# A change to a kernel

A Trainium2 kernel in raw Bass. Each change is traced through the code before it is run; then its result is given, and at the end why.

## The inputs

From the reference program:

~~~python
kernel_name = 'mk_adaln_d2_jaxref_r8_8c9f8e'
~~~

The reference program's inputs, by name, type and shape:

~~~text
L0_attn_x: float32 [8, 512, 128]
L0_attn_Wc_down: float32 [128, 64]
L0_attn_Wq_up: float32 [64, 128]
L0_attn_Wkv_up: float32 [64, 16]
L0_attn_Wc_proj: float32 [128, 128]
L0_ffn_Wr: float32 [128, 8]
L0_ffn_W1: float32 [8, 128, 512]
L0_ffn_b1: float32 [8, 512]
L0_ffn_W2: float32 [8, 512, 128]
L0_ffn_b2: float32 [8, 128]
L0_c: float32 [8, 128]
L0_wmod: float32 [128, 768]
L1_attn_W_qkv: float32 [128, 384]
L1_attn_ln_gamma: float32 [8]
L1_attn_ln_beta: float32 [8]
L1_attn_W_proj: float32 [128, 128]
L1_attn_b_proj: float32 [128]
L1_ffn_W_r: float32 [128, 128]
L1_ffn_W_k: float32 [128, 128]
L1_ffn_W_v: float32 [128, 128]
L1_ffn_mu_r: float32 [128]
L1_ffn_mu_k: float32 [128]
L1_c: float32 [8, 128]
L1_wmod: float32 [128, 768]
~~~

## The kernel

This version passes the check below. Parts that the changes do not touch are left out, as marked.

~~~python
from contextlib import ExitStack
import concourse.bass as bass
from concourse import mybir
F32 = mybir.dt.float32
BF16 = mybir.dt.bfloat16
I32 = mybir.dt.int32
ALU = mybir.AluOpType
ACT = mybir.ActivationFunctionType
AX_X = mybir.AxisListType.X
P = 128
NB, T, D = 8, 512, 128
NT = T // P
NTILE = NB * NT
NH, DH = 16, 8
LAT = 64
NE, DI = 8, 512
CAP = 1024
NC_DI = DI // P
NS = CAP // P
ROW = D + NE
EPS = 1e-5
BIG = 1.0e30
PARTS = 3
NPR = PARTS * PARTS * DH
KR = 96
KM = KR + PARTS
QB = 3
NSTEP = 10
STEPS = [(g, i) for g in range(NT) for i in range(g + 1)]
W1WIN = 64
DIGITS = 15
UNROLL = 5
NCH = 6
def max_groups():
    out = []
    for g in range(NT):
        per = 512 // (P * (g + 1))
        out += [(g, list(range(h, h + per))) for h in range(0, NH, per)]
    return out
GROUPS = max_groups()
NGRP = len(GROUPS)
HEAD_STEPS, BODY_STEPS = 1, 8
SLOTS = 4
def spread_groups():
    cost = [P * (g + 1) * len(hs) + 150 for g, hs in GROUPS]
    out = {(s, x): [] for s in range(NSTEP) for x in range(SLOTS)}
    n = (HEAD_STEPS + BODY_STEPS) * SLOTS
    acc = 0
    for k, c in enumerate(cost):
        s, x = divmod(min(int(acc / sum(cost) * n), n - 1), SLOTS)
        if s < HEAD_STEPS:
            out[NSTEP - HEAD_STEPS + s, x].append((2, k))
        else:
            out[s - HEAD_STEPS, x].append((1, k))
        acc += c
    return out
PLACES = spread_groups()
CHUNKS = [[k for x in range(SLOTS) for k in PLACES[s, x]] for s in range(NSTEP)]
class Shared:
    pass
class Misc:
    def __init__(self, order, banks):
        self.banks = banks
        self.index = {u: k for k, u in enumerate(order)}
    def __contains__(self, u):
        return u in self.index
    def bank(self, u):
        return self.index[u] % self.banks
    def full(self, u):
        return self.index[u] // self.banks + 1
MISC0 = {1: [("bc", -1)], 2: [("hT", 2)], 3: [("lat", 2)], 4: [("q", 2)], 5: [("k", 2)], 6: [("v", 2), ("h2", -2)],
         7: [("m", 1), ("lg", -2)], 8: [("pj", -1)]}
LEAD, TAIL = 2, 2
MIDDLE = 3
def misc_order(sched):
    return [(kind, n + o) for n in range(-LEAD, NB + TAIL) for s in range(NSTEP)
            for kind, o in sched.get(s, []) if 0 <= n + o < NB]
def build(nc, ins, out):
    ctx = ExitStack()
    with ctx:
        program(nc, ctx, ins, out)
def program(nc, ctx, ins, out, stop_after=None):
    def sb(name, shape, dt=F32):
        return ctx.enter_context(nc.sbuf_tensor(name, shape, dt))
    def sem(name):
        return ctx.enter_context(nc.semaphore(name))
    mid = ExitStack()
    a0 = ExitStack()
    def sbm(name, shape, dt=F32):
        return mid.enter_context(nc.sbuf_tensor(name, shape, dt))
    def sb0(name, shape, dt=F32):
        return a0.enter_context(nc.sbuf_tensor(name, shape, dt))
    def dram(name, shape, dt):
        return nc.dram_tensor(name, shape, dt, kind="Internal").ap()
    d_q = [dram(f"d_q{i}", [PARTS, DH, NH, T], BF16) for i in range(2)]
    d_k = [dram(f"d_k{i}", [PARTS, DH, T], BF16) for i in range(2)]
    d_m = [dram(f"d_m{i}", [PARTS, 64, P], BF16) for i in range(2)]
    d_y = [dram(f"d_y{i}", [4, DH + 1, 4, T], F32) for i in range(2)]
    d_r = [dram(f"d_r{i}", [NH, T], F32) for i in range(2)]
    d_tab = dram("d_tab", [NB * T, ROW], F32)
    d_acc = dram("d_acc", [NB * T, D], F32)
    bank = [a0.enter_context(nc.psum_tensor(f"bank{i}", [P, 512], F32)) for i in range(4)]
    ps_s = [a0.enter_context(nc.psum_tensor(f"ps_s{i}", [P, 1024], F32)) for i in range(2)]
    ps_mx, ps_y, ps_misc = bank[0:2], bank[2], bank[3]
    X = sb("X", [P, NTILE, D])
    ident = sb("ident", [P, P])
    identb = sb("identb", [P, P], BF16)
    maskT = sb("maskT", [P, P], BF16)
    neghalf = sb("neghalf", [P, NT])
    onehot = sb("onehot", [NB, NB, P])
    modT = sb("modT", [P, 2, NCH, NB])
    modR = sb("modR", [NB, 2, NCH * D])
    zrow = sb("zrow", [P, D])
    biti = sb("biti", [P, DIGITS, 3], I32)
    bitf = sb("bitf", [P, DIGITS])
    WT = sb("WT", [P, 3, D])
    GG = sb("GG", [P, NB, 3, D])
    WPG = sb("WPG", [P, NB, D])
    WVG = sb("WVG", [P, NB, D])
    BPG = sb("BPG", [P, NB, D])
    m1 = sb("m1", [P, 2])
    gmean = sb("gmean", [P, 2 * NH])
    w_qkv = sb("w_qkv", [P, 3 * D])
    w_proj = sb("w_proj", [P, D])
    b_proj = sb("b_proj", [P, D])
    w_cm = sb("w_cm", [P, 3, D])
    mu = sb("mu", [P, 2])
    gamma = sb("gamma", [P, 1])
    beta = sb("beta", [P, 1])
    SC = sbm("SC", [P, NE, NTILE])
    w1 = sbm("w1", [P, NE, DI])
    w2 = sbm("w2", [P, NE, NC_DI, D])
    b1T = sbm("b1T", [P, NE, NC_DI])
    cT = sb0("cT", [P, 2, NB])
    sT_e = sb0("sT_e", [P, 2, NB])
    siluT = sb0("siluT", [P, 2, NB])
    wmod = sb0("wmod", [P, 2, NCH * D])
    gtmp = sb0("gtmp", [NB, 2, 2, D])
    w_down = sb0("w_down", [P, LAT])
    w_q = sb0("w_q", [LAT, D])
    w_kv = sb0("w_kv", [LAT, 2 * DH])
    w_cp = sb0("w_cp", [P, D])
    w_r = sb0("w_r", [P, NE])
    Q = [sb0(f"Q{i}", [P, NH, T], BF16) for i in range(QB)]
    K = [sb0(f"K{i}", [P, T], BF16) for i in range(QB)]
    VE = [sb0(f"VE{i}", [P, NT, 32]) for i in range(QB)]
    PR = [sb0(f"PR{i}", [P, 4, 512]) for i in range(2)]
    MX = [sb0(f"MX{i}", [P, 64]) for i in range(2)]
    stat = sb0("stat", [P, NT, 6])
    mv = [sb0(f"mv{i}", [P, NT, 2]) for i in range(2)]
    ve = sb0("ve", [P, NT])
    rs = [sb0(f"rs{i}", [P, NT]) for i in range(2)]
    xn = sb0("xn", [P, NT, D])
    hT = sb0("hT", [P, T])
    latT = sb0("latT", [LAT, T])
    qs = sb0("qs", [P, PARTS, T], BF16)
    qr = sb0("qr", [P, T])
    ks = sb0("ks", [DH, PARTS, T], BF16)
    kr = sb0("kr", [DH, T])
    ms = sb0("ms", [64, PARTS, P], BF16)
    mr = sb0("mr", [64, P])
    ysb = [sb0(f"ysb{i}", [P, 512]) for i in range(2)]
    yt = sb0("yt", [P, T])
    lc = sb0("lc", [P, NH * T // P])
    rc = sb0("rc", [P, NH * T // P])
    rl = sb0("rl", [P, T])
    yn = sb0("yn", [P, T])
    wg = sb0("wg", [P, D])
    cbsb = [sb0(f"cbsb{i}", [P, 2, D]) for i in range(2)]
    stat2 = sb0("stat2", [P, NT, 6])
    mv2 = sb0("mv2", [P, NT, 2])
    ve2 = sb0("ve2", [P, NT])
    rs2 = sb0("rs2", [P, NT])
    xn2 = sb0("xn2", [P, NT, D])
    tab = sb0("tab", [P, NT, ROW])
    h2T = sb0("h2T", [P, T])
    lgm = sb0("lgm", [P, NT])
    lge = sb0("lge", [P, NT, NE])
    lgx = sb0("lgx", [P, NT, NE])
    lgs = sb0("lgs", [P, NT])
    lgr = sb0("lgr", [P, NT])
    s_x = [sem(f"x_loaded{b}") for b in range(NB)]
    s_w = sem("weights_loaded")
    s_lw = sem("late_weights_loaded")
    s_phase = sem("phase_done")
    s_cst, s_cst2 = sem("consts_cleared"), sem("consts_ready")
    s_mod_e, s_silu, s_modps, s_modR = sem("mod_exp"), sem("silu_ready"), sem("mod_ps_full"), sem("mod_rows_done")
    names = ["sT_full", "exp_done", "pv_done", "mx_full", "red_done", "misc_full", "misc_free",
             "mv_rdy", "rs_rdy", "xn_rdy", "q1_rdy", "q2_rdy", "q3_rdy", "k1_rdy", "k2_rdy", "k3_rdy",
             "m_rdy", "y_ev", "rc_rdy", "yn_rdy", "cb_rdy", "mv2_rdy", "rs2_rdy", "xn2_rdy", "h2_rdy", "lgx_rdy", "tab_rdy"]
    S = {n: sem("a0_" + n) for n in names}
    dnames = ["q_st0", "q_st1", "k_st0", "k_st1", "q_in0", "q_in1", "m_st", "m_in0", "m_in1", "y_st0", "y_st1",
              "yt_in", "lc_in", "r_st", "rl_in", "tab_st"]
    DS = {n: sem("a0_" + n) for n in dnames}
    s_act, s_dve, s_pool = sem("act_chain"), sem("dve_chain"), sem("pool_chain")
    weights = [
        (cT[:, 0, :], ins["L0_c"].rearrange("b d -> d b")), (cT[:, 1, :], ins["L1_c"].rearrange("b d -> d b")),
        (wmod[:, 0, :], ins["L0_wmod"]), (wmod[:, 1, :], ins["L1_wmod"]),
        (w_down[:, :], ins["L0_attn_Wc_down"]), (w_q[:, :], ins["L0_attn_Wq_up"]), (w_kv[:, :], ins["L0_attn_Wkv_up"]),
        (w_cp[:, :], ins["L0_attn_Wc_proj"]), (w_r[:, :], ins["L0_ffn_Wr"]),
    ]
    N_W = len(weights)
    def per_head(name):
        return bass.AP(ins[name].tensor, 0, [[0, NH], [1, DH], [1, 1]])
    late_weights = [
        (w_qkv[:, :], ins["L1_attn_W_qkv"]), (w_proj[:, :], ins["L1_attn_W_proj"]),
        (b_proj[:, :], bass.AP(ins["L1_attn_b_proj"].tensor, 0, [[0, P], [1, D]])),
        (w_cm[:, 0, :], ins["L1_ffn_W_r"]), (w_cm[:, 1, :], ins["L1_ffn_W_k"]), (w_cm[:, 2, :], ins["L1_ffn_W_v"]),
        (mu[:, 0:1], ins["L1_ffn_mu_r"].rearrange("(p o) -> p o", o=1)),
        (mu[:, 1:2], ins["L1_ffn_mu_k"].rearrange("(p o) -> p o", o=1)),
        (gamma[:, :], per_head("L1_attn_ln_gamma")), (beta[:, :], per_head("L1_attn_ln_beta")),
        (w1[:, :, :], ins["L0_ffn_W1"].rearrange("e d f -> d e f")),
        (b1T[:, :, :], ins["L0_ffn_b1"].rearrange("e (c p) -> p e c", p=P)),
    ] + [(w2[:, e, :, :], ins["L0_ffn_W2"][e].rearrange("(c p) d -> p c d", p=P)) for e in range(NE)]
    block = a0.enter_context(nc.Block())
    M0 = Misc(misc_order(MISC0), 1)
    chains = {}
    def link(eng, s, ins):
        chains[id(s)] = chains.get(id(s), 0) + 1
        ins.then_inc(s, 1)
        eng.wait_ge(s, chains[id(s)])
    def barrier(eng, k):
        eng.drain().then_inc(s_phase, 1)
        eng.wait_ge(s_phase, 5 * k)
    def bc(ap, shape):
        return ap.to_broadcast(shape)
    @block.tensor
    def _(pe):
        pe.wait_ge(s_w, 16 * N_W)
        pe.wait_ge(s_silu, 1)
        for l in range(2):
            for c in range(NCH):
                last = nc.tensor.matmul(ps_misc[:, (l * NCH + c) * NB:(l * NCH + c + 1) * NB],
                                        wmod[:, l, c * D:(c + 1) * D], siluT[:, l, :], start=True, stop=True)
        last.then_inc(s_modps, 1)
        for l in range(2):
            for h in range(2):
                last = nc.tensor.matmul(ps_s[l][0:NB, h * 512:h * 512 + 384], siluT[:, l, :],
                                        wmod[:, l, h * 384:(h + 1) * 384], start=True, stop=True)
        last.then_inc(s_modps, 1)
        barrier(pe, 1)
        def acquire(u):
            if M0.index[u] >= 1:
                pe.wait_ge(S["misc_free"], M0.index[u])
        def scores_T(b, s, half):
            g, i = STEPS[s]
            if b == 0 and s == 0 and half == 0:
                pe.wait_ge(s_modR, 2)
            if s == 0 and half == 0:
                pe.wait_ge(DS[f"m_in{b % 2}"], 48 * (b // 2 + 1))
            t2 = 2 * (NSTEP * b + s) + half
            if t2 >= 2:
                pe.wait_ge(S["exp_done"], t2 - 1)
            for hh in range(2):
                hg = 2 * half + hh
                last = nc.tensor.matmul(ps_s[half][:, 512 * hh:512 * hh + 512], K[b % QB][0:KM, P * i:P * i + P],
                                        Q[b % QB][0:KM, 4 * hg:4 * hg + 4, P * g:P * g + P],
                                        start=True, stop=(i < g))
            if i == g:
                for hh in range(2):
                    last = nc.tensor.matmul(ps_s[half][:, 512 * hh:512 * hh + 512], maskT[:, :],
                                            bc(identb[:, :].unsqueeze(1), [P, 4, P]), start=False, stop=True)
            last.then_inc(S["sT_full"], 1)
        def values(t, part):
            b, s = divmod(t, NSTEP)
            g, i = STEPS[s]
            if part == 1:
                return
            pe.wait_ge(S["exp_done"], 2 * t + 2)
            if s == 0:
                pe.wait_ge(S["misc_free"], M0.full(("v", b)))
            if i == 0 and NT * b + g >= 1:
                pe.wait_ge(S["y_ev"], NT * b + g)
            for j in range(4):
                last = nc.tensor.matmul(ps_y[32 * j:32 * j + 32, :], VE[b % QB][:, i, :], PR[t % 2][:, j, :],
                                        start=(i == 0), stop=(i == g), tile_position=(0, 32 * j))
            last.then_inc(S["pv_done"], 1)
        def maxima(n, groups):
            for o, k in groups:
                b = n + o
                if not 0 <= b < NB:
                    continue
                g, hs = GROUPS[k]
                G = NGRP * b + k
                w = P * (g + 1)
                if k == 0:
                    pe.wait_ge(DS[f"q_in{b % 2}"], 64 * (b // 2 + 1))
                if G >= 2:
                    pe.wait_ge(S["red_done"], G - 1)
                for x, h in enumerate(hs):
                    nc.tensor.matmul(ps_mx[G % 2][:, x * w:(x + 1) * w], Q[b % QB][0:KR, h, P * g:P * g + P],
                                     K[b % QB][0:KR, 0:w], start=(x == 0), stop=False, skip_group_check=True)
                diag = ps_mx[G % 2][:, 0:len(hs) * w].rearrange("p (x w) -> p x w", w=w)[:, :, w - P:w]
                nc.tensor.matmul(diag, identb[:, :], bc(maskT[:, :].unsqueeze(1), [P, len(hs), P]),
                                 start=False, stop=True, skip_group_check=True).then_inc(S["mx_full"], 1)
        def misc(kind, b):
            acquire((kind, b))
            m = ps_misc
            if kind == "hT":
                pe.wait_ge(S["xn_rdy"], b + 1)
                for i in range(NT):
                    last = nc.tensor.transpose(m[:, P * i:P * i + P], xn[:, i, :], ident[:, :])
            elif kind == "lat":
                last = nc.tensor.matmul(m[0:LAT, :], w_down[:, :], hT[:, :], start=True, stop=True)
            elif kind == "q":
                last = nc.tensor.matmul(m[:, :], w_q[:, :], latT[:, :], start=True, stop=True)
            elif kind == "k":
                last = nc.tensor.matmul(m[0:DH, :], w_kv[:, 0:DH], latT[:, :], start=True, stop=True)
            elif kind == "v":
                for i in range(NT):
                    last = nc.tensor.matmul(m[:, DH * i:DH * i + DH], latT[:, P * i:P * i + P], w_kv[:, DH:2 * DH],
                                            start=True, stop=True)
            elif kind == "m":
                pe.wait_ge(S["red_done"], NGRP * (b + 1))
                last = nc.tensor.transpose(m[0:64, 0:P], MX[b % 2][:, :], ident[:, :])
            elif kind == "bc":
                pe.wait_ge(s_modR, 2)
                last = nc.tensor.matmul(m[:, 0:384], onehot[:, b, :], modR[:, 0, 2 * D:5 * D], start=True, stop=True)
            elif kind == "pj":
                pe.wait_ge(S["yn_rdy"], b + 1)
                for i in range(NT):
                    last = nc.tensor.matmul(m[:, P * i:P * i + P], yn[:, P * i:P * i + P], wg[:, :],
                                            start=True, stop=True)
            elif kind == "h2":
                pe.wait_ge(S["h2_rdy"], b + 1)
                for i in range(NT):
                    last = nc.tensor.transpose(m[:, P * i:P * i + P], tab[:, i, 0:D], ident[:, :])
            elif kind == "lg":
                for i in range(NT):
                    last = nc.tensor.matmul(m[:, NE * i:NE * i + NE], h2T[:, P * i:P * i + P], w_r[:, :],
                                            start=True, stop=True)
            last.then_inc(S["misc_full"], 1)
        for n in range(-LEAD, NB + TAIL):
            for s in range(NSTEP):
                t = NSTEP * n + s - 1
                for x in range(SLOTS):
                    if x < 2 and 0 <= n < NB:
                        scores_T(n, s, x)
                    if x >= 2 and 0 <= t < NSTEP * NB:
                        values(t, x - 2)
                    maxima(n, PLACES[s, x])
                    if x == MIDDLE:
                        uses = [u for u in MISC0.get(s, []) if (u[0], n + u[1]) in M0]
                        for kind, o in uses[:1]:
                            misc(kind, n + o)
                for kind, o in uses[1:]:
                    misc(kind, n + o)
        barrier(pe, 2)
    @block.scalar
    def _(act):
        act.wait_ge(s_w, 16 * N_W)
        nc.scalar.activation(sT_e[:, :, :], cT[:, :, :], ACT.Exp, scale=-1.0).then_inc(s_mod_e, 1)
        barrier(act, 1)
        def full(u):
            act.wait_ge(S["misc_full"], M0.full(u))
        def misc(kind, b):
            m = ps_misc
            if kind == "hT":
                full((kind, b))
                nc.scalar.activation(hT[:, :], m[:, :], ACT.Identity, bias=modT[:, 0, 0, b:b + 1],
                                     scale=modT[:, 0, 1, b:b + 1]).then_inc(S["misc_free"], 1)
            elif kind == "lat":
                full((kind, b))
                nc.scalar.activation(latT[:, :], m[0:LAT, :], ACT.Copy).then_inc(S["misc_free"], 1)
            elif kind == "q":
                full((kind, b))
                if b >= 1:
                    act.wait_ge(DS[f"q_st{(b - 1) % 2}"], 16 * PARTS * ((b - 1) // 2 + 1))
                nc.scalar.activation(qs[:, 0, :], m[:, :], ACT.Copy).then_inc(S["q1_rdy"], 1)
            elif kind == "k":
                full((kind, b))
                if b >= 1:
                    act.wait_ge(DS[f"k_st{(b - 1) % 2}"], 16 * ((b - 1) // 2 + 1))
                nc.scalar.activation(ks[:, 0, :], m[0:DH, :], ACT.Copy).then_inc(S["k1_rdy"], 1)
            elif kind == "bc":
                full((kind, b))
                if b >= 2:
                    act.wait_ge(S["h2_rdy"], b - 1)
                nc.scalar.activation(cbsb[b % 2][:, :, :], m[:, D:3 * D].rearrange("p (a d) -> p a d", a=2),
                                     ACT.Copy).then_inc(S["cb_rdy"], 1)
            elif kind == "h2":
                full((kind, b))
                nc.scalar.activation(h2T[:, :], m[:, :], ACT.Copy).then_inc(S["misc_free"], 1)
        def y_out(Y):
            b, g = divmod(Y, NT)
            act.wait_ge(S["pv_done"], NSTEP * b + STEPS.index((g, g)) + 1)
            if Y >= 2:
                act.wait_ge(DS[f"y_st{Y % 2}"], 64 * (Y // 2))
            nc.scalar.activation(ysb[Y % 2][:, :], ps_y[:, :], ACT.Copy).then_inc(S["y_ev"], 1)
        for n in range(-LEAD, NB + TAIL):
            for s in range(NSTEP):
                t = NSTEP * n + s
                if 0 <= n < NB:
                    for half in range(2):
                        act.wait_ge(S["sT_full"], 2 * t + half + 1)
                        if t >= 2:
                            act.wait_ge(S["pv_done"], t - 1)
                        nc.scalar.activation(PR[t % 2][:, 2 * half:2 * half + 2, :],
                                             ps_s[half][:, :].rearrange("p (a f) -> p a f", a=2), ACT.Exp,
                                             scale=DH ** -0.5).then_inc(S["exp_done"], 1)
                if 0 <= t - 1 < NSTEP * NB:
                    b, ps = divmod(t - 1, NSTEP)
                    g, i = STEPS[ps]
                    if g == i:
                        y_out(NT * b + g)
                for kind, o in MISC0.get(s, []):
                    if (kind, n + o) in M0:
                        misc(kind, n + o)
                if s == 8 and 0 <= n - 2 < NB:
                    b = n - 2
                    act.wait_ge(S["misc_free"], M0.full(("lg", b)))
                    nc.scalar.activation(lgx[:, :, :], lge[:, :, :], ACT.Exp).then_inc(S["lgx_rdy"], 1)
        barrier(act, 2)
    @block.vector
    def _(dve):
        def lk(ins):
            link(dve, s_dve, ins)
        nc.vector.memset(neghalf[:, :], -0.5)
        nc.vector.memset(zrow[:, :], 0.0)
        for v in VE:
            nc.vector.memset(v[:, :, :], 0.0)
        lk(nc.vector.memset(K[0][:, :].bitcast(F32), 0.0))
        for k in K[1:]:
            lk(nc.vector.memset(k[:, :].bitcast(F32), 0.0))
        for v in VE:
            nc.vector.memset(v[:, :, DH:DH + 1], 1.0)
        for k in K:
            lk(nc.vector.memset(k[KR:KM, :], -1.0))
        dve.wait_ge(s_mod_e, 1)
        lk(nc.vector.tensor_scalar_add(sT_e[:, :, :], sT_e[:, :, :], 1.0))
        lk(nc.vector.reciprocal(siluT[:, :, :], sT_e[:, :, :]))
        nc.vector.tensor_tensor(siluT[:, :, :], siluT[:, :, :], cT[:, :, :], ALU.mult).then_inc(s_silu, 1)
        dve.wait_ge(s_modps, 1)
        lk(nc.vector.tensor_copy(modT[:, :, :, :].rearrange("p l c b -> p (l c b)"), ps_misc[:, 0:2 * NCH * NB]))
        for c in (1, 4):
            lk(nc.vector.tensor_scalar_add(modT[:, :, c, :], modT[:, :, c, :], 1.0))
        barrier(dve, 1)
        dve.wait_ge(s_modps, 2)
        for l in range(2):
            lk(nc.vector.tensor_copy(modR[:, l, :].rearrange("b (h f) -> b h f", h=2),
                                     ps_s[l][0:NB, :].rearrange("b (h f) -> b h f", h=2)[:, :, 0:384]))
        gates = modR[:, :, :].rearrange("b l (h r) -> b l h r", h=2)[:, :, :, 2 * D:3 * D]
        for l in range(2):
            lk(nc.vector.tensor_scalar(gtmp[:, l, :, :], gates[:, l, :, :], 0.0, 2.0, ALU.is_ge, ALU.mult))
            lk(nc.vector.scalar_tensor_tensor(gates[:, l, :, :], gtmp[:, l, :, :], -1.0, gates[:, l, :, :],
                                              ALU.add, ALU.mult))
            lk(nc.vector.tensor_scalar(gates[:, l, :, :], gates[:, l, :, :], 0.25, None, ALU.max))
            lk(nc.vector.scalar_tensor_tensor(gates[:, l, :, :], gtmp[:, l, :, :], -1.0, gates[:, l, :, :],
                                              ALU.add, ALU.mult))
            nc.vector.tensor_scalar_add(modR[:, l, 4 * D:5 * D], modR[:, l, 4 * D:5 * D], 1.0).then_inc(s_modR, 1)
        def full(u):
            dve.wait_ge(S["misc_full"], M0.full(u))
        def free(u):
            dve.wait_ge(S["misc_free"], M0.full(u))
        def norm_stats(src, st, m_, rdy):
            for i in range(NT):
                last = nc.vector.bn_stats(st[:, i, :], src[:, i, :])
            lk(last)
            for i in range(NT):
                last = nc.vector.bn_aggr(m_[:, i, :], st[:, i, :])
            last.then_inc(rdy, 1)
        def misc(kind, b):
            m = ps_misc
            if kind == "q":
                dve.wait_ge(S["q1_rdy"], b + 1)
                if b >= 1:
                    dve.wait_ge(S["q3_rdy"], b)
                nc.vector.tensor_tensor(qr[:, :], m[:, :], qs[:, 0, :], ALU.subtract).then_inc(S["misc_free"], 1)
                free((kind, b))
                nc.vector.tensor_copy(qs[:, 1, :], qr[:, :]).then_inc(S["q2_rdy"], 1)
            elif kind == "k":
                dve.wait_ge(S["k1_rdy"], b + 1)
                if b >= 1:
                    dve.wait_ge(S["k3_rdy"], b)
                nc.vector.tensor_tensor(kr[:, :], m[0:DH, :], ks[:, 0, :], ALU.subtract).then_inc(S["misc_free"], 1)
                free((kind, b))
                nc.vector.tensor_copy(ks[:, 1, :], kr[:, :]).then_inc(S["k2_rdy"], 1)
            elif kind == "v":
                full((kind, b))
                nc.vector.tensor_copy(VE[b % QB][:, :, 0:DH],
                                      m[:, 0:NT * DH].rearrange("p (i d) -> p i d", d=DH)).then_inc(S["misc_free"], 1)
            elif kind == "m":
                full((kind, b))
                if b >= 1:
                    dve.wait_ge(DS["m_st"], 16 * b)
                lk(nc.vector.tensor_copy(ms[:, 0, :], m[0:64, 0:P]))
                nc.vector.tensor_tensor(mr[:, :], m[0:64, 0:P], ms[:, 0, :], ALU.subtract).then_inc(S["misc_free"], 1)
                free((kind, b))
                lk(nc.vector.tensor_copy(ms[:, 1, :], mr[:, :]))
                nc.vector.tensor_tensor(ms[:, 2, :], mr[:, :], ms[:, 1, :], ALU.subtract).then_inc(S["m_rdy"], 1)
            elif kind == "bc":
                dve.wait_ge(S["cb_rdy"], b + 1)
                nc.vector.tensor_tensor(wg[:, :], m[:, 0:D], w_cp[:, :], ALU.mult).then_inc(S["misc_free"], 1)
            elif kind == "pj":
                full((kind, b))
                nc.vector.tensor_tensor(X[:, NT * b:NT * b + NT, :], X[:, NT * b:NT * b + NT, :],
                                        m[:, :].rearrange("p (i d) -> p i d", i=NT), ALU.add).then_inc(S["misc_free"], 1)
            elif kind == "lg":
                full((kind, b))
                lg = m[:, 0:NT * NE].rearrange("p (i e) -> p i e", i=NT)
                lk(nc.vector.tensor_reduce(lgm[:, :], lg, AX_X, ALU.max))
                if b >= 1:
                    dve.wait_ge(S["lgx_rdy"], b)
                nc.vector.tensor_tensor(lge[:, :, :], lg, bc(lgm[:, :].unsqueeze(2), [P, NT, NE]),
                                        ALU.subtract).then_inc(S["misc_free"], 1)
        for n in range(-LEAD, NB + TAIL):
            for s in range(NSTEP):
                for o, k in CHUNKS[s]:
                    b = n + o
                    if 0 <= b < NB:
                        g, hs = GROUPS[k]
                        G = NGRP * b + k
                        w = P * (g + 1)
                        dve.wait_ge(S["mx_full"], G + 1)
                        if k == 0 and b >= 2:
                            dve.wait_ge(S["misc_full"], M0.full(("m", b - 2)))
                        c = NH * g + hs[0]
                        nc.vector.tensor_reduce(MX[b % 2][:, c:c + len(hs)],
                                                ps_mx[G % 2][:, 0:len(hs) * w].rearrange("p (x w) -> p x w", w=w),
                                                AX_X, ALU.max).then_inc(S["red_done"], 1)
                b = n + 2
                if 0 <= b < NB and s == 0:
                    dve.wait_ge(s_x[b], 16)
                    norm_stats(X[:, NT * b:NT * b + NT, :], stat, mv[b % 2], S["mv_rdy"])
                b = n - 2
                if 0 <= b < NB and s == 0:
                    dve.wait_ge(S["misc_free"], M0.full(("pj", b)))
                    if b >= 1:
                        dve.wait_ge(S["xn2_rdy"], b)
                    norm_stats(X[:, NT * b:NT * b + NT, :], stat2, mv2, S["mv2_rdy"])
                b = n - 1
                if 0 <= b < NB and s == 3:
                    dve.wait_ge(DS["lc_in"], 16 * (b + 1))
                    if b >= 1:
                        dve.wait_ge(DS["r_st"], 16 * b)
                    nc.vector.reciprocal(rc[:, :], lc[:, :]).then_inc(S["rc_rdy"], 1)
                for kind, o in MISC0.get(s, []):
                    if (kind, n + o) in M0:
                        misc(kind, n + o)
                b = n - 2
                if 0 <= b < NB and s == 9:
                    dve.wait_ge(S["lgx_rdy"], b + 1)
                    lk(nc.vector.tensor_reduce(lgs[:, :], lgx[:, :, :], AX_X, ALU.add))
                    lk(nc.vector.reciprocal(lgr[:, :], lgs[:, :]))
                    if b >= 1:
                        dve.wait_ge(DS["tab_st"], 16 * b)
# ... lines 547 to 553 left out
        def lk(ins):
            link(pool, s_pool, ins)
# ... lines 556 to 570 left out
        def norm_apply(dst, src, m_, r_, rdy):
            for i in range(NT):
                last = nc.gpsimd.tensor_scalar(dst[:, i, :], src[:, i, :], m_[:, i, 0:1], r_[:, i:i + 1],
                                               ALU.subtract, ALU.mult)
            last.then_inc(rdy, 1)
# ... lines 576 to 632 left out
        def y_store(Y):
            b, g = divmod(Y, NT)
            sp.wait_ge(S["y_ev"], Y + 1)
            if g == 0 and b >= 2:
                sp.wait_ge(DS["yt_in"], 64 * (b - 1))
                sp.wait_ge(DS["lc_in"], 16 * (b - 1))
            for j in range(4):
                sp.dma_start(d_y[b % 2][j][:, :, P * g:P * g + P],
                             ysb[Y % 2][32 * j:32 * j + DH + 1, :].rearrange("p (h q) -> p h q", q=P)
                             ).then_inc(DS[f"y_st{Y % 2}"], 16)
# ... lines 643 to 760 left out
def moe(nc, ctx, g):
    ph = ExitStack()
    def sb(name, shape, dt=F32):
        return ph.enter_context(nc.sbuf_tensor(name, shape, dt))
    def sem(name):
        return ctx.enter_context(nc.semaphore(name))
    def bc(ap, shape):
        return ap.to_broadcast(shape)
    NG = P // NE
    ST = sb("ST", [P, 2 * P])
# ... lines 771 to 785 left out
    TH = sb("TH", [P, NE])
# ... lines 787 to 801 left out
    A = sb("A", [P, NE, NTILE, 2 * NS], BF16)
    R = [sb(f"R{i}", [P, NTILE, P], BF16) for i in range(2)]
# ... lines 804 to 807 left out
    XG = [sb(f"XG{i}", [P, NS, ROW]) for i in range(3)]
    XT = [sb(f"XT{i}", [P, CAP]) for i in range(2)]
    H = [sb(f"H{i}", [P, NC_DI, 512]) for i in range(2)]
    yb = sb("yb", [P, 512])
    Y = [sb(f"Y{i}", [P, NS, D]) for i in range(2)]
    ps_x = [ph.enter_context(nc.psum_tensor(f"ps_x{i}", [P, 512], F32)) for i in range(2)]
    ps_h = [ph.enter_context(nc.psum_tensor(f"ps_h{i}", [P, 512], F32)) for i in range(2)]
    ps_o = [ph.enter_context(nc.psum_tensor(f"ps_o{i}", [P, 512], F32)) for i in range(2)]
    ps_l = ph.enter_context(nc.psum_tensor("ps_l", [P, 512], F32))
    ps_r = ph.enter_context(nc.psum_tensor("ps_r", [P, 512], F32))
# ... lines 818 to 829 left out
    def link(eng, s, ins):
        g.chains[id(s)] = g.chains.get(id(s), 0) + 1
        ins.then_inc(s, 1)
        eng.wait_ge(s, g.chains[id(s)])
    def barrier(eng, k):
        eng.drain().then_inc(g.s_phase, 1)
        eng.wait_ge(g.s_phase, 5 * k)
# ... lines 837 to 839 left out
        def lk(ins):
            link(pool, s_pool, ins)
# ... lines 842 to 858 left out
        def gathers(e):
            pool.wait_ge(idx_rdy, e + 1)
            if e >= 3:
                pool.wait_ge(x_ps, 2 * (e - 2))
                pool.wait_ge(y_rdy, 2 * (e - 2))
            for k in range(NS):
                nc.gpsimd.indirect_dma_start(out=XG[e % 3][:, k, :], out_offset=None, in_=g.d_tab,
                                             in_offset=bass.IndirectOffsetOnAxis(ap=idx[:, e, k:k + 1], axis=0)
                                             ).then_inc(gat[e % 3][k // 4], 16)
        def scatters(e):
            if e >= 1:
                pool.wait_ge(scat, 16 * NS * e)
            for k in range(NS):
                if k % 4 == 0:
                    pool.wait_ge(y_rdy, 2 * e + k // 4 + 1)
                nc.gpsimd.indirect_dma_start(out=g.d_acc, out_offset=bass.IndirectOffsetOnAxis(ap=idx[:, e, k:k + 1], axis=0),
                                             in_=Y[e % 2][:, k, :], in_offset=None,
                                             compute_op=ALU.add).then_inc(scat, 16)
# ... lines 877 to 885 left out
    def _(dve):
        def lk(ins):
            link(dve, s_dve, ins)
        V = nc.vector
# ... lines 890 to 928 left out
        def ranks(dst, ps):
            lk(V.tensor_copy(tot[:, :, :], ps[:, 256:512].rearrange("p (e t) -> p e t", t=NTILE)))
            lk(V.tensor_tensor_scan(run[:, :, :].rearrange("p e t -> p (e t)"),
                                    onesv[:, :, :].rearrange("p e t -> p (e t)"),
                                    tot[:, :, :].rearrange("p e t -> p (e t)"), 0.0, ALU.mult, ALU.add))
            lk(V.tensor_tensor(run[:, :, :], run[:, :, :], tot[:, :, :], ALU.subtract))
            lk(V.tensor_tensor(dst[:, :, :], run[:, :, :], ps[:, 0:256].rearrange("p (e t) -> p e t", t=NTILE), ALU.add))
# ... lines 936 to 951 left out
        def tile_onehot(e):
            wide = [P, NTILE, NS]
            lk(V.tensor_tensor(ohA[:, :, :], bc(stilef[:, e, :].unsqueeze(2), wide), bc(kval[:, :].unsqueeze(1), wide),
                               ALU.is_equal))
            V.tensor_tensor(A[:, e, :, 0:NS], ohA[:, :, :], bc(iota[:, 0:NTILE].unsqueeze(2), wide), ALU.mult)
            lk(V.tensor_scalar(A[:, e, :, NS:2 * NS], ohA[:, :, :], iota_p[:, 0:1], None, ALU.mult))
        def onehot(e):
            tile_onehot(e)
            if e >= 2:
                dve.wait_ge(l_ps, e - 1)
            V.tensor_tensor(R[e % 2][:, :, :], bc(iota[:, :].unsqueeze(1), [P, NTILE, P]),
                            bc(slotf[:, e, :].unsqueeze(2), [P, NTILE, P]), ALU.is_equal).then_inc(R_rdy, 1)
        def index(e):
            dve.wait_ge(l_ps, e + 1)
            lk(V.tensor_copy(lst[:, :], ps_l[:, 0:2 * NS]))
            nc.vector.scalar_tensor_tensor(lstf[:, :], lst[:, 0:NS], float(P), lst[:, NS:2 * NS], ALU.mult,
                                           ALU.add).then_inc(l_free, 1)
            dve.wait_ge(l_free, e + 1)
            V.tensor_copy(idx[:, e, :], lstf[:, :]).then_inc(idx_rdy, 1)
# ... lines 971 to 999 left out
    def _(pe):
        T_ = nc.tensor
# ... lines 1002 to 1031 left out
        def lists(e):
            pe.wait_ge(R_rdy, e + 1)
            if e == 0:
                pe.wait_ge(wT_cp, 1)
            if e >= 1:
                pe.wait_ge(l_free, e)
            for t in range(NTILE):
                last = T_.matmul(ps_l[:, 0:2 * NS], R[e % 2][:, t, :], A[:, e, t, :], start=(t == 0), stop=(t == NTILE - 1))
            last.then_inc(l_ps, 1)
        def rows_T(e):
            for h in range(2):
                pe.wait_ge(gat[e % 3][h], 16 * 4 * (e // 3 + 1))
                if e >= 1:
                    pe.wait_ge(x_cp, 2 * e - 1 + h)
                for k in range(4):
                    last = T_.transpose(ps_x[h][:, P * k:P * k + P], XG[e % 3][:, 4 * h + k, 0:D], g.ident[:, :])
                last.then_inc(x_ps, 1)
        def first(e):
            for h in range(2):
                pe.wait_ge(x_cp, 2 * e + h + 1)
                for c in range(NC_DI):
                    u = NC_DI * (2 * e + h) + c
                    if u >= 2:
                        pe.wait_ge(h_cp, u - 1)
                    T_.matmul(ps_h[u % 2][:, :], g.w1[:, e, P * c:P * c + P], XT[e % 2][:, 512 * h:512 * h + 512],
                              start=True, stop=True).then_inc(h_ps, 1)
        def second(e):
            for h in range(2):
                pe.wait_ge(h_cp, NC_DI * (2 * e + h + 1))
                if e >= 1:
                    pe.wait_ge(o_cp, 2 * e - 1 + h)
                else:
                    pe.wait_ge(gg_cp, NB)
                for k in range(4):
                    for c in range(NC_DI):
                        last = T_.matmul(ps_o[h][:, P * k:P * k + P], H[h][:, c, P * k:P * k + P], g.w2[:, e, c, :],
                                         start=(c == 0), stop=(c == NC_DI - 1))
                last.then_inc(o_ps, 1)
# ... lines 1070 to 1106 left out
    def _(sp):
        sp.dma_start(B2[:, :, :].rearrange("p e d -> p (e d)"), bass.AP(g.ins["L0_ffn_b2"].tensor, 0, [[0, P], [1, NE * D]])
                     ).then_inc(b2_in, 16)
        barrier(sp, 3)
# ... lines 1111 to 1114 left out
NU = 2 * NT
HU = NH // 2
DV = DH + 1
EARLY = 1
RSQRT_MAGIC = float(0x5F3759DF)
def block1(nc, ctx, g, out, dump=False):
    if dump:
        sd = ctx.enter_context(nc.semaphore("dumped"))
        with nc.Block() as block:
            @block.sync
            def _(sp):
                sp.dma_start(out.rearrange("b t d -> (b t) d"), g.d_acc).then_inc(sd, 16)
                sp.wait_ge(sd, 16)
        return
    ph = ExitStack()
    def sb(name, shape, dt=F32):
        return ph.enter_context(nc.sbuf_tensor(name, shape, dt))
    def sem(name):
        return ctx.enter_context(nc.semaphore(name))
    def bc(ap, shape):
        return ap.to_broadcast(shape)
# ... lines 1136 to 1138 left out
    KB = [sb(f"KB{i}", [P, NH, T]) for i in range(2)]
    QT = [sb(f"QT{i}", [P, T]) for i in range(2)]
    KT = sb("KT", [P, T])
    VF = [sb(f"VF{i}", [P, NT * HU * 2 * 2 * DV + 32]) for i in range(3)]
    VB = [v[:, 0:NT * HU * 2 * 2 * DV].rearrange("p (i a w x) -> p i a w x", i=NT, a=HU, w=2) for v in VF]
    yrow = [sb(f"yrow{i}", [P, 2 * P]) for i in range(2)]
    AC = sb("AC", [P, NT, D])
# ... lines 1146 to 1152 left out
    QK = [sb(f"QK{i}", [P, NT, 2 * D]) for i in range(2)]
# ... lines 1154 to 1157 left out
    QKN = sb("QKN", [P, NT, 2 * D])
    mxs = [sb(f"mxs{i}", [P, HU]) for i in range(2)]
    SU = [sb(f"SU{i}", [P, 512]) for i in range(2)]
    PB = [sb(f"PB{i}", [P, 512]) for i in range(2)]
    PT = [sb(f"PT{i}", [P, 512]) for i in range(2)]
    rcp = sb("rcp", [P, 2, NH])
    YN = sb("YN", [P, NT, D])
# ... lines 1165 to 1170 left out
    GT = sb("GT", [P, T + 1])
    t1 = sb("t1", [P, 2, T])
    xm = sb("xm", [P, 2, T])
    KA = sb("KA", [P, T])
    KA2 = sb("KA2", [P, T])
    RT = sb("RT", [P, T])
    OU = sb("OU", [P, NT, D])
    ps = [ph.enter_context(nc.psum_tensor(f"b1ps{i}", [P, 512], F32)) for i in range(8)]
# ... lines 1179 to 1183 left out
    S = {n: sem("b1_" + n) for n in names}
# ... lines 1185 to 1189 left out
    M = Misc(order, 3)
    def link(eng, s, ins):
        g.chains[id(s)] = g.chains.get(id(s), 0) + 1
        ins.then_inc(s, 1)
        eng.wait_ge(s, g.chains[id(s)])
    def barrier(eng, k):
        eng.drain().then_inc(g.s_phase, 1)
        eng.wait_ge(g.s_phase, 5 * k)
    def m_of(u):
        return ps_m[M.bank(u)]
    def full(eng, u):
        eng.wait_ge(S[f"misc_full{M.bank(u)}"], M.full(u))
    def free(u):
        return S[f"misc_free{M.bank(u)}"]
    def evacuated(eng, u):
        eng.wait_ge(free(u), M.full(u))
    def newton(eng, lk):
        v_, y_, w_ = var[:, :, :], rq[:, :, :], nwt[:, :, :]
        for step in range(3):
            lk(eng.tensor_tensor(w_, v_, y_, ALU.mult))
            lk(eng.tensor_tensor(w_, w_, y_, ALU.mult))
            lk(eng.tensor_scalar(w_, w_, -0.5, 1.5, ALU.mult, ALU.add))
            last = eng.tensor_tensor(y_, y_, w_, ALU.mult)
            if step < 2:
                lk(last)
        last.then_inc(S["rq"], 1)
    block = ph.enter_context(nc.Block())
    @block.tensor
    def _(pe):
        T_ = nc.tensor
        def misc(kind, b):
            u = (kind, b)
            m = m_of(u)
            if M.full(u) >= 2:
                pe.wait_ge(free(u), M.full(u) - 1)
            if kind == "hT":
                pe.wait_ge(S["xn"], b + 1)
                for i in range(NT):
                    last = T_.transpose(m[:, P * i:P * i + P], xn[:, i, :], ident[:, :])
            elif kind[:2] == "qk":
                i = int(kind[2])
                evacuated(pe, ("hT", b))
                T_.matmul(m[:, 0:2 * D], hT[:, P * i:P * i + P], wqk, start=True, stop=True)
                for w in range(2):
                    for h2 in range(2):
                        last = T_.matmul(m[64 * h2:64 * h2 + 64, 2 * D + 64 * w:2 * D + 64 * w + 64],
                                         hT[:, P * i + 64 * w:P * i + 64 * w + 64],
                                         g.w_qkv[:, 2 * D:3 * D].rearrange("c (a b d) -> c b a d", b=2, d=DH)[:, h2],
                                         start=True, stop=True, tile_position=(0, 64 * h2), skip_group_check=True)
            elif kind == "kT" or kind == "qT":
                pe.wait_ge(S["qkn"], b + 1)
                o = D if kind == "kT" else 0
                for i in range(NT):
                    last = T_.transpose(m[:, P * i:P * i + P], QKN[:, i, o:o + D], ident[:, :])
            elif kind == "yT":
                pe.wait_ge(S["yn"], NT * (b + 1))
                for i in range(NT):
                    last = T_.transpose(m[:, P * i:P * i + P], YN[:, i, :], ident[:, :])
            elif kind == "pj":
                evacuated(pe, ("yT", b))
                for i in range(NT):
                    last = T_.matmul(m[:, P * i:P * i + P], yT[:, P * i:P * i + P], WPG[:, b, :], start=True, stop=True)
            elif kind == "gT":
                pe.wait_ge(S["xn2"], b + 1)
                for i in range(NT):
                    last = T_.transpose(m[:, P * i:P * i + P], xn2[:, i, :], ident[:, :])
            elif kind == "ck":
                pe.wait_ge(S["xm"], b + 1)
                last = T_.matmul(m[:, :], WT[:, 1, :], xm[:, 1, :], start=True, stop=True)
            elif kind == "cr":
                for i in range(NT):
                    last = T_.matmul(m[:, P * i:P * i + P], xm[:, 0, P * i:P * i + P], WT[:, 0, :], start=True, stop=True)
            elif kind == "kv":
                pe.wait_ge(S["ka2"], b + 1)
                for i in range(NT):
                    last = T_.matmul(m[:, P * i:P * i + P], KA2[:, P * i:P * i + P], WVG[:, b, :], start=True, stop=True)
            last.then_inc(S[f"misc_full{M.bank(u)}"], 1)
# ... lines 1267 to 1280 left out
        def transposes(U):
            pe.wait_ge(S["exp"], U + 1)
            if U >= 1:
                pe.wait_ge(S["pt"], U)
            for k in range(HU // 2):
                last = T_.transpose(ps_t[:, P * k:P * k + P], PB[U % 2][:, P * k:P * k + P], ident[:, :])
            last.then_inc(S["t_ps"], 1)
# ... lines 1288 to 1301 left out
        def rows_T(tile):
            pe.wait_ge(S["yrow"], tile + 1)
            if tile >= 1:
                pe.wait_ge(S["yn"], tile)
            for hh in range(2):
                last = T_.transpose(ps_n[:, P * hh:P * hh + P], yrow[tile % 2][:, P * hh:P * hh + P], ident[:, :])
            last.then_inc(S["n_ps"], 1)
        for n in range(-LEAD1, NB + TAIL1):
            for u in range(NU):
                U = NU * n + u
# ... lines 1312 to 1323 left out
    def _(act):
        A_ = nc.scalar
# ... lines 1326 to 1328 left out
        def misc(kind, b):
            u = (kind, b)
            m = m_of(u)
            if kind == "hT":
                full(act, u)
                A_.activation(hT[:, :], m[:, :], ACT.Identity, bias=modT[:, 1, 0, b:b + 1],
                              scale=modT[:, 1, 1, b:b + 1]).then_inc(free(u), 1)
            elif kind[:2] == "qk":
                i = int(kind[2])
                t = NT * b + i
                full(act, u)
                if t >= 2:
                    act.wait_ge(S["var"], t - 1)
                A_.activation(sq[t % 2][:, :], m[:, 0:2 * D], ACT.Square).then_inc(S["sq"], 1)
                if i == 0 and b >= 2:
                    act.wait_ge(S["qkn"], b - 1)
                A_.activation(QK[b % 2][:, i, :], m[:, 0:2 * D], ACT.Copy).then_inc(S["qk_cp"], 1)
                if b >= 3:
                    act.wait_ge(S["v_ps"], NU * (b - 3) + 2 * i + 2)
                if b < 3 and i == 0:
                    act.wait_ge(S["vz"], b + 1)
                mv4 = m[:, 2 * D:3 * D].rearrange("p (w a d) -> p a w d", w=2, d=DH)
                A_.activation(VB[b % 3][0:64, i, :, :, 0:DH], mv4[0:64], ACT.Copy)
                A_.activation(VB[b % 3][64:P, i, :, :, DV:DV + DH], mv4[64:P], ACT.Copy).then_inc(free(u), 1)
            elif kind == "kT":
                full(act, u)
                if b >= 1:
                    act.wait_ge(k_in[(b - 1) % 2], 16 * NH * ((b - 1) // 2 + 1))
                A_.activation(KT[:, :], m[:, :], ACT.Identity, bias=g.beta[:, 0:1], scale=g.gamma[:, 0:1]
                              ).then_inc(free(u), 1)
            elif kind == "qT":
                full(act, u)
                if b >= 2:
                    act.wait_ge(S["s_ps"], NU * (b - 1))
                A_.activation(QT[b % 2][:, :], m[:, :], ACT.Identity, bias=g.beta[:, 0:1], scale=g.gamma[:, 0:1]
                              ).then_inc(free(u), 1)
            elif kind == "yT":
                full(act, u)
                A_.activation(yT[:, :], m[:, :], ACT.Copy).then_inc(free(u), 1)
            elif kind == "gT":
                full(act, u)
                if b >= 1:
                    act.wait_ge(S["xm"], b)
                A_.activation(GT[:, 1:T + 1], m[:, :], ACT.Identity, bias=modT[:, 1, 3, b:b + 1],
                              scale=modT[:, 1, 4, b:b + 1]).then_inc(free(u), 1)
                evacuated(act, u)
                A_.activation(t1[:, 0, :], GT[:, 1:T + 1], ACT.Copy, scale=g.mu[:, 0:1])
                A_.activation(t1[:, 1, :], GT[:, 1:T + 1], ACT.Copy, scale=g.mu[:, 1:2]).then_inc(S["t1"], 1)
            elif kind == "ck":
                full(act, u)
                if b >= 1:
                    act.wait_ge(S["ka2"], b)
                A_.activation(KA[:, :], m[:, :], ACT.Relu).then_inc(free(u), 1)
            elif kind == "cr":
                full(act, u)
                if b >= 1:
                    evacuated(act, ("kv", b - 1))
                A_.activation(RT[:, :], m[:, :], ACT.Tanh, scale=0.5).then_inc(free(u), 1)
        for n in range(-LEAD1, NB + TAIL1):
            for u in range(NU):
                U = NU * n + u
# ... lines 1390 to 1409 left out
    def _(dve):
        V = nc.vector
        def lk(ins):
            link(dve, s_dve, ins)
# ... lines 1414 to 1418 left out
        def norm_stats(src, st, m_, rdy):
            for i in range(NT):
                last = V.bn_stats(st[:, i, :], src[:, i, :])
            lk(last)
            for i in range(NT):
                last = V.bn_aggr(m_[:, i, :], st[:, i, :])
            last.then_inc(rdy, 1)
        def misc(kind, b):
            u = (kind, b)
            m = m_of(u)
            if kind[:2] == "qk":
                i = int(kind[2])
                t = NT * b + i
                dve.wait_ge(S["sq"], t + 1)
                if i == 0 and b >= 1:
                    dve.wait_ge(S["rq"], b)
                V.tensor_reduce(var[:, i, :], sq[t % 2][:, :].rearrange("p (h d) -> p h d", d=DH), AX_X,
                                ALU.add).then_inc(S["var"], 1)
            elif kind == "pj":
                full(dve, u)
                dve.wait_ge(S["bp"], b + 1)
                Xb = X[:, NT * b:NT * b + NT, :]
                V.tensor_tensor(Xb, Xb, m[:, :].rearrange("p (i d) -> p i d", i=NT), ALU.add).then_inc(free(u), 1)
                evacuated(dve, u)
                norm_stats(Xb, stat2, mv2, S["mv2"])
            elif kind == "kv":
                full(dve, u)
                evacuated(dve, ("cr", b))
                if b >= 1:
                    dve.wait_ge(S["xo"], b)
                V.scalar_tensor_tensor(OU[:, :, :].rearrange("p i d -> p (i d)"), RT[:, :], 1.0, m[:, :], ALU.add,
                                       ALU.mult).then_inc(free(u), 1)
        for n in range(-LEAD1, NB + TAIL1):
            for u in range(NU):
                U = NU * n + u
# ... lines 1454 to 1480 left out
                W = U - 2
# ... lines 1482 to 1523 left out
    def _(pool):
        G = nc.gpsimd
        def lk(ins):
            link(pool, s_pool, ins)
        def norm_apply(dst, src, m_, r_, rdy):
            for i in range(NT):
                last = G.tensor_scalar(dst[:, i, :], src[:, i, :], m_[:, i, 0:1], r_[:, i:i + 1],
                                       ALU.subtract, ALU.mult)
            last.then_inc(rdy, 1)
        def rstd(ve_, m_, dst, rdy):
            lk(G.tensor_scalar(ve_[:, :], m_[:, :, 1], EPS, None, ALU.add))
            G.tensor_tensor(dst[:, :], ve_[:, :], g.neghalf[:, :], ALU.pow).then_inc(rdy, 1)
# ... lines 1536 to 1608 left out
_INS = ["L0_attn_x", "L0_attn_Wc_down", "L0_attn_Wq_up", "L0_attn_Wkv_up", "L0_attn_Wc_proj", "L0_ffn_Wr", "L0_ffn_W1",
# ... lines 1610 to 1612 left out
def kernel(**inputs):
# ... lines 1614 to 1618 left out
    for name in _INS:
        a = np.ascontiguousarray(inputs[name])
        arrays[name] = a
        aps[name] = nc.dram_tensor(name, a.shape, mybir.dt.from_np(a.dtype), kind="ExternalInput").ap()
    out = nc.dram_tensor("y", (NB, T, D), F32, kind="ExternalOutput").ap()
# ... lines 1624 to 1627 left out
~~~

## The check

Each version is built for the chip and then run in the instruction-level simulator with its race detector on. The run must end, and the outputs must be finite and agree with the reference within bounds. A version can fail by a data race, a semaphore race, a deadlock, NaN or inf, wrong values, a read of memory that it has not written, or a refusal by the build. The simulator fills memory that was never written with NaN and refuses most reads of bytes that still belong to an earlier tile.

## Change 1, to the kernel above

~~~diff
--- before.py
+++ after.py
@@ -71,7 +71,7 @@
 MISC0 = {1: [("bc", -1)], 2: [("hT", 2)], 3: [("lat", 2)], 4: [("q", 2)], 5: [("k", 2)], 6: [("v", 2), ("h2", -2)],
          7: [("m", 1), ("lg", -2)], 8: [("pj", -1)]}
 LEAD, TAIL = 2, 2
-MIDDLE = 3
+MIDDLE = 0
 def misc_order(sched):
     return [(kind, n + o) for n in range(-LEAD, NB + TAIL) for s in range(NSTEP)
             for kind, o in sched.get(s, []) if 0 <= n + o < NB]
~~~

### Trace

1. The diff has one hunk: `MIDDLE = 3` becomes `MIDDLE = 0`. Its printed reader is `if x == MIDDLE:` in the tensor loop of `program`. No buffer, shape or semaphore total changes. What moves is the place in the PE queue where the first misc use of each step is issued: from after slot 3's `maxima` to after slot 0's `maxima`. The bank touched is `ps_misc`; the semaphores are `misc_free`, `misc_full` and whatever each misc kind waits on.

2. New order inside one step: `scores_T(n, s, 0)`, `maxima` of slot 0, `misc(uses[0])`, then slots 1, 2 and 3 with `scores_T` half 1, `values` and their `maxima`, then `uses[1:]`. `uses` is now bound at x = 0, so the loop after the slots still finds it. The order of misc uses among themselves is unchanged, so the indices of `M0` still match.

3. Does `ps_misc` get overwritten early? `acquire` waits `misc_free >= M0.index[u]`, so each use starts only after all earlier uses were freed. For b = 0 at n = -2 the order is hT 0, lat 1, q 2, k 3, v 4; then hT(1) is 5, up to v(1) = 9, and m(0) is 10. The bank stays serialised in the new place.

4. Can a misc use now wait on something that the PE itself issues later in the same step? The kinds with further waits are hT (`xn_rdy`), bc (`s_modR`), pj (`yn_rdy`), h2 (`h2_rdy`) and m (`red_done`). For q, DVE handles step 4's `CHUNKS[4]` before its `misc("q")`, but the PE continues past q into slots 1 to 3 of step 4 and blocks on q's release only at step 5. That one closes. The producers behind `xn_rdy` and `yn_rdy` lie partly in left-out pool lines.

5. The m kind: `pe.wait_ge(S["red_done"], NGRP * (b + 1))`. `MISC0` gives `7: [("m", 1), ("lg", -2)]`, so m for b = n + 1 is issued at step 7. Where are the groups of that b placed? GROUPS has 4 for g = 0, 8 for g = 1, 16 for g = 2 and 16 for g = 3, hence NGRP = 44. Costs are 662, 662, 384 + 150 = 534, and 662. The sum is 28 * 662 + 16 * 534 = 18536 + 8544 = 27080. The slot count n is (1 + 8) * 4 = 36.

6. The last placements follow from `int(acc / sum(cost) * n)`. For k = 43, acc = 26418, giving 35.12, so slot 35. For k = 42, acc = 25756, giving 34. For k = 41, acc = 25094, giving 33. For k = 40, acc = 24432, giving 32. With divmod by 4 and `s - HEAD_STEPS`, slots 32 to 35 become (7,0), (7,1), (7,2), (7,3), all with o = 1, hence b = n + 1, the same batch as m.

7. First trip that meets this: n = -1, s = 7. `("lg", -3)` is not in M0, so `uses = [("m", 1)]` and `misc("m", 0)` is first. At x = 0 the PE issues group 40, then enters `misc("m", 0)`. `acquire` needs `misc_free >= 10`, which v(1) supplies at step 6. Next comes `red_done >= 44`.

8. Who raises `red_done`? Only DVE's `tensor_reduce` over `ps_mx`, once per group, behind `dve.wait_ge(S["mx_full"], G + 1)`. `mx_full` is raised by the last matmul of each group in `maxima`. Groups 41, 42 and 43 stand behind the blocked wait in the PE's own stream. So `mx_full` stops at 41, DVE stops at G = 41 waiting for 42, and `red_done` stops at 41. The PE needs 44. Neither side can advance, whatever the timing.

9. With the old value 3, m came after (7,3), so group 43 was already issued; the old place was exactly late enough.

10. Is anything met earlier? In n = -2 only hT to v and the head groups at step 9 run; misc uses run in the old order with the same `acquire` guards, and hT(1) at n = -1, step 2 waits on `xn_rdy`, whose statistics DVE makes at step 0. No unordered access appears in the printed lines.

11. Weighing: a cycle PE → DVE → PE at n = -1, step 7, certain on every schedule, with 41 reached against 44 needed. Nothing found precedes it. The forecast is a deadlock.

Verdict before the run: it deadlocks (chance of passing: 2 in 100).

### Result

The version deadlocked.

~~~text
DeadlockException: Deadlock detected!
simulate(): machine quiescent with 38 timeline(s) still parked — deadlock:
  core 0 I-249: parked on SemWait { wait: SyncWait { sync_type: semaphore, id: 121, ant_name: Some("a0_red_done"), wait_mode: sem_ge_imm, wait_value: Some(44), wait_reg: None }, receive_overhead_ns: 29 }
  core 0 I-2694: parked on SemWait { wait: SyncWait { sync_type: semaphore, id: 117, ant_name: Some("a0_sT_full"), wait_mode: sem_ge_imm, wait_value: Some(1), wait_reg: None }, receive_overhead_ns: 8 }
[cut]
~~~

## Trying a fix

Step 8 found it. I-249, parked on `a0_red_done` with wait value 44, is `misc("m", 0)`, ahead of groups 41 to 43. I-2694, on `a0_sT_full` for 1, awaits scores not yet issued. The message is cut. Only m must follow its step's slots.

~~~diff
--- before.py
+++ after.py
@@ -342,7 +342,8 @@
                     if x == MIDDLE:
                         uses = [u for u in MISC0.get(s, []) if (u[0], n + u[1]) in M0]
-                        for kind, o in uses[:1]:
+                        early = 0 if ("m", 1) in uses else 1
+                        for kind, o in uses[:early]:
                             misc(kind, n + o)
-                for kind, o in uses[1:]:
+                for kind, o in uses[early:]:
                     misc(kind, n + o)
         barrier(pe, 2)
~~~

With m present, both step 7 uses follow slot 3, so group 43 is issued before the wait for 44; m still precedes lg. Every other first use stays at slot 0, and `acquire` needs only releases from earlier steps. Bank order and counts are unchanged. The remaining risk is a producer in the left-out pool or SP lines, behind `xn_rdy`, `h2_rdy` or `yn_rdy`, that needs a later slot of the same step; that looks unlikely. Chance of passing: 90 in 100.

The patched version passed the check.

The run confirms that both cuts of `uses` together end the deadlock; the patched version was not run on a chip. It cures the fault and gives up the early place for m alone. "Only m must follow" is too narrow: behind m, lg must too, and behind v, h2 must, since the `acquire` of each waits for a release that DVE makes only after that step's groups. So "releases from earlier steps" does not hold for lg or h2 as second uses, whose predecessors are freed within the step.

## Why change 1 failed

The rule comes from the code: before an engine's stream reaches a wait, it must have issued every instruction of its own on which the increments that the wait needs depend. Here the producers run through another engine, but they start in the same PE queue. Before the change, the place after the last slot's `maxima` protected the m transpose.

The Trainium skill's hang guide lists unsatisfiable waits as a cause of hangs, so a chip would hang too (not run).

The trace in hindsight. The forecast was right. Steps 5 to 8 decided it, and they recount. Step 4 left hT and pj partly on left-out pool lines; the patched version still issues those kinds after slot 0 and passes, which settles that their early place does not block. Step 10's finding of nothing earlier agrees with the message, whose parked PE wait is the m wait.

To carry over. When a wait is moved earlier in one engine's stream, count how many of the producers it needs that same engine has already issued, using the schedule table's real slot numbers. Do so for each kind that shares the moved place, because here only m fails.
